# A change to a kernel

A Trainium2 kernel in raw Bass. Each change is traced through the code before it is run; then its result is given, and at the end why.

## The inputs

From the reference program:

~~~python
kernel_name = 'mk_adj_resnorm_d4_adj_r2_c7b944'
~~~

The reference program's inputs, by name, type and shape:

~~~text
x: float32 [4096, 128]
adj: float32 [4096, 4096]
L0_gnn_W_msg: float32 [128, 128]
L0_gnn_b_msg: float32 [128]
L0_gnn_W_ih: float32 [384, 128]
L0_gnn_W_hh: float32 [384, 128]
L0_gnn_b_ih: float32 [384]
L0_gnn_b_hh: float32 [384]
L1_gnn_embed: float32 [128, 128]
L1_gnn_layer: float32 [256, 128]
L1_gnn_embed_bias: float32 [128]
L1_gnn_layer_bias: float32 [128]
L2_gnn_H_v: float32 [128, 1]
L3_gnn_v_node_feats: float32 [4096, 128]
L3_gnn_uv_W1: float32 [128, 128]
L3_gnn_uv_b1: float32 [128]
L3_gnn_uv_W2: float32 [128, 128]
L3_gnn_uv_b2: float32 [128]
L3_gnn_uv_W3: float32 [128, 128]
L3_gnn_uv_b3: float32 [128]
L3_gnn_vu_W1: float32 [128, 128]
L3_gnn_vu_b1: float32 [128]
L3_gnn_vu_W2: float32 [128, 128]
L3_gnn_vu_b2: float32 [128]
L3_gnn_vu_W3: float32 [128, 128]
L3_gnn_vu_b3: float32 [128]
~~~

## The kernel

This version passes the check below. Parts that the changes do not touch are left out, as marked.

~~~python
import concourse.bass as bass
from concourse import mybir
from contextlib import ExitStack
FP32 = mybir.dt.float32
ALU = mybir.AluOpType
ACT = mybir.ActivationFunctionType
AX = mybir.AxisListType
N, F = 4096, 128
P = 128
TILES = N // P
BW = 512
BLOCKS = N // BW
QT = BW // P
CHUNKS = TILES // QT
NEG = -1e9
EPS = 1e-7
MAX_TANH = 1.0 - 1e-6
LN_EPS = 1e-5
SLOPE = 0.01
GRU, HYPER, ATTN, MLP0, ROUNDS = 0, 1, 2, 3, 5
PASSES = MLP0 + ROUNDS
SMALL = {GRU: 6, HYPER: 6, ATTN: 1}
GROUPS, TURN_BUFS = TILES // QT, 4
HALF_ROW = N // 2
LOWEST = -3.0e38
(W_MSG, W_IH, W_HH, W_EMBED, W_TOP, W_BOT, W_UV, W_VU, W_ALL) = (0, 1, 4, 7, 8, 9, 10, 13, 16)
(C_MSG, C_IH, C_HH, C_UV, C_VU, C_ALL) = (0, 1, 4, 7, 9, 11)
R_EMBED, R_LAYER, R_HV, R_UV, R_VU, R_ALL = range(6)
class Steps:
    def __init__(self, engine, sem):
        self.engine, self.sem, self.n = engine, sem, 0
    def count(self, instruction):
        self.n += 1
        instruction.then_inc(self.sem, 1)
    def wait(self):
        self.engine.wait_ge(self.sem, self.n)
    def then(self, instruction):
        self.count(instruction)
        self.wait()
    def restart(self):
        self.engine.sem_clear(self.sem)
        self.n = 0
def small_before(layer, b):
    at = {GRU: 0, HYPER: SMALL[GRU] * BLOCKS, ATTN: (SMALL[GRU] + SMALL[HYPER]) * BLOCKS,
          PASSES - 1: (SMALL[GRU] + SMALL[HYPER] + SMALL[ATTN]) * BLOCKS}[layer]
    return b * SMALL.get(layer, 1) + at
def build(nc, adj, adj_rows, x_nodes, x_feats, weights, columns, rows, out):
    with ExitStack() as ctx:
        def sb(name, *shape):
            return ctx.enter_context(nc.sbuf_tensor(name, [P, *shape], FP32))
        def sem(name):
            return ctx.enter_context(nc.semaphore(name))
        ring = sb("ring", CHUNKS, QT, BW)
        nodes = [sb(f"nodes{i}", TILES, F) for i in range(4)]
        x_in, x_gru, lifted, top_part = nodes
        x_hyper, x_attn = x_gru, lifted
        rounds = [x_attn, x_in, x_gru, x_in, x_gru]
        written = [x_in, x_gru, x_in, x_gru, None]
        xT = sb("xT", N)
        w = sb("w", W_ALL, P)
        cols = sb("cols", C_ALL)
        bias_rz = sb("bias_rz", 2)
        brow = sb("brow", R_ALL, F)
        ident = sb("ident", P)
        ones = sb("ones", P)
        x_sq = sb("x_sq", TILES)
        bias_sq = sb("bias_sq", 2)
        aggT = sb("aggT", BW)
        sqT = sb("sqT", BW)
        t = [sb(f"t{i}", BW) for i in range(6)]
        score_row = xT
        mask = sb("mask", 2, HALF_ROW)
        turned = [sb(f"turned{i}", BW) for i in range(TURN_BUFS)]
        half_max = sb("half_max", 2)
        row_max = sb("row_max", 2, QT)
        minus_max = sb("minus_max", QT)
        half_sum = sb("half_sum", 2, 2, QT)
        stats = sb("stats", QT, 6)
        mv = sb("mv", QT, 2)
# ... lines 80 to 82 left out
        acc = ctx.enter_context(nc.psum_tensor("acc", [P, 2, BW], FP32))
        epi = ctx.enter_context(nc.psum_tensor("epi", [P, 6, BW], FP32))
        e = [epi[:, i, :] for i in range(6)]
        adj_loaded = [sem(f"adj_loaded{c}") for c in range(CHUNKS)]
        adj_used = sem("adj_used")
        params_loaded = sem("params_loaded")
        feats_loaded = sem("feats_loaded")
        consts_ready = sem("consts_ready")
        bias_ready = sem("bias_ready")
        agg_copied = sem("agg_copied")
        mm_done = sem("mm_done")
        act_part = sem("act_part")
        dve_part = sem("dve_part")
# ... lines 96 to 102 left out
        nodes_ready = sem("nodes_ready")
        hidden_lin = sem("hidden_lin")
        score_ready = sem("score_ready")
        masked = sem("masked")
        scaled = sem("scaled")
        logits_ready = sem("logits_ready")
        probs_ready = sem("probs_ready")
        probs_turned = sem("probs_turned")
        turn_copied = sem("turn_copied")
        out_ready, out_stored = sem("out_ready"), sem("out_stored")
        dve_steps, pool_steps = sem("dve_steps"), sem("pool_steps")
        SLOTS = {GRU: 5, HYPER: 2, ATTN: 0}
        def mm_before(p, b):
            per = [SLOTS.get(k, 3) for k in range(PASSES)]
            return b * per[p] + sum(per[:p]) * BLOCKS
        block = ctx.enter_context(nc.Block())
        @block.sync
        def _(sp):
            sp.dma_start(w[:, :, :], weights).then_inc(params_loaded, 16)
            sp.dma_start(cols[:, :], columns).then_inc(params_loaded, 16)
            sp.dma_start(brow[:, :, :].rearrange("p r f -> p (r f)"),
                         rows.to_broadcast([P, R_ALL * F])).then_inc(params_loaded, 16)
            def load(g, b, c, first=False):
                if not first:
                    sp.wait_ge(adj_used, (g - 1) * CHUNKS + c + 1)
                sp.dma_start(ring[:, c, :, :], adj[b, c]).then_inc(adj_loaded[c], 16)
            def load_rows(g, b, c):
                sp.wait_ge(adj_used, (g - 1) * CHUNKS + c + 1)
                sp.dma_start(ring[:, c, :, :].rearrange("p q w -> p (q w)"),
                             adj_rows[b, c // 2, :, c % 2, :]).then_inc(adj_loaded[c], 16)
            sp.dma_start(x_in[:, 0:QT, :], x_nodes[:, 0:QT, :]).then_inc(feats_loaded, 16)
            for c in range(CHUNKS):
                load(0, 0, c, first=True)
                if c == 0:
                    sp.dma_start(x_in[:, QT:, :], x_nodes[:, QT:, :]).then_inc(feats_loaded, 16)
            sp.dma_start(xT[:, :], x_feats).then_inc(feats_loaded, 16)
            for p in range(PASSES):
                with sp.Fori(0 if p else 1, BLOCKS) as b:
                    for c in range(CHUNKS):
                        (load_rows if p == ATTN else load)(b + p * BLOCKS, b, c)
            sp.wait_ge(out_stored, 16 * BLOCKS)
        @block.gpsimd
        def _(pool):
            steps = Steps(pool, pool_steps)
            steps.then(nc.gpsimd.memset(ident[:, :], 0.0))
            nc.gpsimd.affine_select(out=ident[:, :], in_=ident[:, :], compare_op=ALU.not_equal,
                                    fill=1.0, base=0, pattern=[[-1, P]],
                                    channel_multiplier=1).then_inc(consts_ready, 1)
            nc.gpsimd.memset(ones[:, :], 1.0).then_inc(consts_ready, 1)
            def store(b):
                pool.wait_ge(out_ready, b + 1)
                nc.gpsimd.dma_start(out[:, bass.ds(b * QT, QT), :],
                                    top_part[:, bass.ds(b * QT, QT), :]).then_inc(out_stored, 16)
            pool.wait_ge(score_ready, BLOCKS)
            with pool.Fori(0, BLOCKS) as b:
                for k in range(QT):
                    pool.wait_ge(masked, b * QT + (k + 1))
                    half = ring[:, 2 * k + 1, :, :].rearrange("p q w -> p (q w)")
                    nc.gpsimd.tensor_tensor(half, half, score_row[:, HALF_ROW:],
                                            ALU.mult).then_inc(scaled, 1)
            with pool.Fori(0, BLOCKS) as b:
                store(b)
        @block.tensor
        def _(pe):
            def mm(o, lhsT, rhs, start=True, stop=True):
                return nc.tensor.matmul(o, lhsT, rhs, start=start, stop=stop)
            def weight(k):
                return w[:, k, :]
            def gru_msg(b):
                pe.wait_ge(agg_copied, b + 1)
                mm(e[0][:, :], weight(W_MSG), aggT[:, :]).then_inc(mm_done, 1)
            def gru_gates(b):
                pe.wait_ge(act_part, b * 2 + 1)
                feats = xT[:, bass.ds(b * BW, BW)]
                for g in range(2):
                    mm(e[1 + g][:, :], weight(W_IH + g), t[0][:, :], stop=False)
                    mm(e[1 + g][:, :], weight(W_HH + g), feats, start=False)
                mm(e[3][:, :], weight(W_IH + 2), t[0][:, :])
                mm(e[4][:, :], weight(W_HH + 2), feats).then_inc(mm_done, 1)
            def to_nodes(dst, src, done):
                for q in range(QT):
                    last = nc.tensor.transpose(dst[:, q * P:(q + 1) * P],
                                               src[:, q * P:(q + 1) * P], ident[:, :])
                last.then_inc(done, 1)
            def gru_turn(b):
                pe.wait_ge(dve_part, b + 1)
                to_nodes(e[5], t[3], mm_done)
            def gru_turn_back(b):
                pe.wait_ge(ln_out, b + 1)
                to_nodes(e[0], t[4], mm_done)
            def gru_embed(b):
                pe.wait_ge(act_part, b * 2 + 2)
                for k, o in ((W_EMBED, e[1]), (W_TOP, e[2])):
                    for q in range(QT):
                        s = slice(q * P, (q + 1) * P)
                        last = mm(o[:, s], t[5][:, s], weight(k))
                last.then_inc(mm_done, 1)
            def hyper_out(b):
                pe.wait_ge(agg_copied, b + (BLOCKS + 1))
                for q in range(QT):
                    s = slice(q * P, (q + 1) * P)
                    mm(e[0][:, s], aggT[:, s], weight(W_BOT))
                for q in range(QT):
                    last = mm(e[1][:, q:q + 1], sqT[:, q * P:(q + 1) * P], ones[:, 0:1])
                last.then_inc(mm_done, 1)
            def hyper_score(b):
                pe.wait_ge(dve_part, b + (BLOCKS + 1))
                to_nodes(e[2], t[4], mm_done)
            def mlp_slots(r):
                k = (W_UV, W_VU)[r % 2]
                n = r * BLOCKS
                def first(b):
                    pe.wait_ge(agg_copied, b + (MLP0 * BLOCKS + n + 1))
                    mm(e[0][:, :], weight(k), aggT[:, :]).then_inc(mm_done, 1)
                def second(b):
                    pe.wait_ge(dve_part, 2 * b + (2 * BLOCKS + 2 * n + 1))
                    mm(e[1][:, :], weight(k + 1), t[0][:, :]).then_inc(mm_done, 1)
                def third(b):
                    pe.wait_ge(dve_part, 2 * b + (2 * BLOCKS + 2 * n + 2))
                    for q in range(QT):
                        s = slice(q * P, (q + 1) * P)
                        last = mm(e[2][:, s], t[1][:, s], weight(k + 2))
                    last.then_inc(mm_done, 1)
                return {0: first, 2: second, 4: third}
            slots = [{0: gru_msg, 1: gru_gates, 3: gru_turn, 5: gru_turn_back, 6: gru_embed},
                     {0: hyper_out, 6: hyper_score}, {}]
            slots += [mlp_slots(r) for r in range(ROUNDS)]
            def run_slot(p, b, c):
                if c in slots[p]:
                    slots[p][c](b)
            def aggregate(p, value, b, bank, before, first=False):
                g = b + p * BLOCKS
                for c in range(CHUNKS):
                    if p and first:
                        pe.wait_ge(nodes_ready, (p - 1) * BLOCKS + c + 1)
                    pe.wait_ge(adj_loaded[c], g * 16 + 16)
                    for q in range(QT):
                        j = c * QT + q
                        last = mm(acc[:, bank, :], value[:, j, :], ring[:, c, q, :],
                                  start=j == 0, stop=j == TILES - 1)
                    last.then_inc(adj_used, 1)
                    if before:
                        run_slot(*before, c)
            def attend(b, bank):
                def turn(k, g):
                    n = k * GROUPS + g
                    if g % (GROUPS // 2) == 0:
                        pe.wait_ge(probs_ready, b * (2 * QT) + (2 * k + 2 * g // GROUPS + 1))
                    if not (first and n < TURN_BUFS):
                        pe.wait_ge(turn_copied, b * (QT * GROUPS) + (n - TURN_BUFS + 1))
                    row = ring[:, 2 * k:2 * k + 2, :, :].rearrange("p c q w -> p (c q w)")
                    for q in range(QT):
                        j = g * QT + q
                        last = nc.tensor.transpose(e[g % TURN_BUFS][:, q * P:(q + 1) * P],
                                                   row[:, j * P:(j + 1) * P], ident[:, :])
                    last.then_inc(probs_turned, 1)
                def aggregate_group(k, g):
                    n = k * GROUPS + g
                    pe.wait_ge(turn_copied, b * (QT * GROUPS) + (n + 1))
                    for q in range(QT):
                        j = g * QT + q
                        last = mm(acc[:, bank, k * P:(k + 1) * P],
                                  turned[g % TURN_BUFS][:, q * P:(q + 1) * P],
                                  x_hyper[:, j, :], start=j == 0, stop=j == TILES - 1)
                    if g % (GROUPS // 2) == GROUPS // 2 - 1:
                        last.then_inc(adj_used, 1)
                first = isinstance(b, int) and b == 0
                every = [(k, g) for k in range(QT) for g in range(GROUPS)]
                for n, (k, g) in enumerate(every):
                    turn(k, g)
                    if n:
                        aggregate_group(*every[n - 1])
                aggregate_group(*every[-1])
            pe.wait_ge(params_loaded, 48)
            pe.wait_ge(consts_ready, 2)
            pe.wait_ge(feats_loaded, 48)
            for p in range(PASSES):
                value = [x_in, lifted, x_hyper, *rounds][p]
                if p == ATTN:
                    for c in range(CHUNKS):
                        run_slot(HYPER, BLOCKS - 1, c)
                    attend(0, 0)
                    with pe.Fori(0, (BLOCKS - 2) // 2) as i:
                        for k in (1, 2):
                            attend(i * 2 + k, k % 2)
                    attend(BLOCKS - 1, (BLOCKS - 1) % 2)
                    continue
                aggregate(p, value, 0, 0, (p - 1, BLOCKS - 1) if p else None, first=True)
                with pe.Fori(0, (BLOCKS - 2) // 2) as i:
                    for k in (1, 2):
                        aggregate(p, value, i * 2 + k, k % 2, (p, i * 2 + (k - 1)))
                aggregate(p, value, BLOCKS - 1, (BLOCKS - 1) % 2, (p, BLOCKS - 2))
            for c in range(CHUNKS):
                run_slot(PASSES - 1, BLOCKS - 1, c)
        @block.scalar
        def _(act):
            def aggregated(p, b):
                act.wait_ge(adj_used, (b + p * BLOCKS) * CHUNKS + CHUNKS)
            def temps_free(p, b):
                if 0 < p < PASSES - 1:
                    act.wait_ge(nodes_ready, b + p * BLOCKS)
                elif not isinstance(b, int):
                    act.wait_ge(nodes_ready if p == 0 else out_ready, b)
            def small(layer, b, k, func):
                act.wait_ge(small_asked, small_before(layer, b) + k)
                nc.scalar.activation(s_out[:, :], s_in[:, :], func).then_inc(small_done, 1)
            def gru(b):
                aggregated(GRU, b)
                nc.scalar.activation(aggT[:, :], acc[:, b % 2, :], ACT.Copy).then_inc(agg_copied, 1)
                temps_free(GRU, b)
                act.wait_ge(mm_done, mm_before(GRU, b) + 1)
                nc.scalar.activation(t[0][:, :], e[0][:, :], ACT.Relu,
                                     bias=cols[:, C_MSG:C_MSG + 1]).then_inc(act_part, 1)
                act.wait_ge(mm_done, mm_before(GRU, b) + 2)
                for g in range(2):
                    last = nc.scalar.activation(t[1 + g][:, :], e[1 + g][:, :], ACT.Sigmoid,
                                                bias=bias_rz[:, g:g + 1])
                last.then_inc(gate_rz, 1)
                act.wait_ge(gate_lin, b + 1)
                nc.scalar.activation(t[3][:, :], t[1][:, :], ACT.Tanh,
                                     bias=cols[:, C_IH + 2:C_IH + 3]).then_inc(gate_new, 1)
                small(GRU, b, 1, ACT.Sqrt)
                act.wait_ge(ln_out, b + 1)
                nc.scalar.activation(x_gru[:, bass.ds(b * QT, QT), :].rearrange("p q f -> p (q f)"),
                                     t[4][:, :], ACT.Copy)
                act.wait_ge(mm_done, mm_before(GRU, b) + 4)
                nc.scalar.activation(t[5][:, :], e[0][:, :], ACT.Copy).then_inc(act_part, 1)
                act.wait_ge(mm_done, mm_before(GRU, b) + 5)
                nc.scalar.activation(t[0][:, :], e[1][:, :], ACT.Copy).then_inc(w_copied, 1)
                nc.scalar.activation(top_part[:, bass.ds(b * QT, QT), :].rearrange("p q f -> p (q f)"),
                                     e[2][:, :], ACT.Copy).then_inc(top_copied, 1)
                for k, func in enumerate((ACT.Sqrt, ACT.Ln, ACT.Tanh, ACT.Sqrt, ACT.Ln)):
                    small(GRU, b, k + 2, func)
            def hyper(b):
                aggregated(HYPER, b)
                nc.scalar.activation(aggT[:, :], acc[:, b % 2, :], ACT.Copy)
                nc.scalar.activation(sqT[:, :], acc[:, b % 2, :], ACT.Square).then_inc(agg_copied, 1)
                for k, func in enumerate((ACT.Sqrt, ACT.Tanh, ACT.Sqrt, ACT.Ln, ACT.Tanh, ACT.Sqrt)):
                    small(HYPER, b, k + 1, func)
                act.wait_ge(mm_done, mm_before(HYPER, b) + 2)
                nc.scalar.activation(score_row[:, bass.ds(b * BW, BW)], e[2][:, :],
                                     ACT.Copy).then_inc(score_ready, 1)
            def exponentials(b, k, h):
                b, k = (b + 1, 0) if k == QT else (b, k)
                act.wait_ge(logits_ready, b * QT + (k + 1))
                half = ring[:, 2 * k + h, :, :].rearrange("p q w -> p (q w)")
                nc.scalar.activation(half, half, ACT.Exp, bias=minus_max[:, k:k + 1],
                                     accum_out=half_sum[:, b % 2, h, k:k + 1])\
                    .then_inc(probs_ready, 1)
            def attn(b, last=False):
                for k in range(QT):
                    for g in range(GROUPS):
                        act.wait_ge(probs_turned, (b * QT + k) * GROUPS + (g + 1))
                        nc.scalar.activation(turned[g % TURN_BUFS][:, :], e[g % TURN_BUFS][:, :],
                                             ACT.Copy).then_inc(turn_copied, 1)
                        if g in (1, 5) and not (last and k == QT - 1):
                            exponentials(b, k + 1, g // (GROUPS // 2))
                    if k == 1 and not (isinstance(b, int) and b == 0):
                        small(ATTN, b - 1, 1, ACT.Sqrt)
            def mlp(r, b):
                p = MLP0 + r
                aggregated(p, b)
                nc.scalar.activation(aggT[:, :], acc[:, b % 2, :], ACT.Copy).then_inc(agg_copied, 1)
                temps_free(p, b)
                for k in range(2):
                    act.wait_ge(mm_done, mm_before(p, b) + (k + 1))
                    c = (C_UV, C_VU)[r % 2] + k
                    nc.scalar.activation(t[2 + k][:, :], e[k][:, :], ACT.Identity,
                                         bias=cols[:, c:c + 1]).then_inc(hidden_lin, 1)
                if p == PASSES - 1:
                    small(p, b, 1, ACT.Sqrt)
            act.wait_ge(params_loaded, 48)
            act.wait_ge(bias_ready, 1)
            gru(0)
            with act.Fori(1, BLOCKS) as b:
                gru(b)
            with act.Fori(0, BLOCKS) as b:
                hyper(b)
            for h in range(2):
                exponentials(0, 0, h)
            attn(0)
            with act.Fori(1, BLOCKS - 1) as b:
                attn(b)
            attn(BLOCKS - 1, last=True)
            small(ATTN, BLOCKS - 1, 1, ACT.Sqrt)
            for r in range(ROUNDS - 1):
                with act.Fori(0, BLOCKS) as b:
                    mlp(r, b)
            mlp(ROUNDS - 1, 0)
            with act.Fori(1, BLOCKS) as b:
                mlp(ROUNDS - 1, b)
        @block.vector
        def _(dve):
            v = nc.vector
            steps = Steps(dve, dve_steps)
            then = steps.then
            row = [sc[:, k, :] for k in range(24)]
            A, B, C, R, Q = row[:5]
            HALF = slice(0, QT)
            REST = slice(QT, 2 * QT)
            def at(buffer, b):
                return buffer[:, bass.ds(b * QT, QT), :]
            def tiles(x):
                return x[:, :].rearrange("p (q f) -> p q f", q=QT)
            def per_row(x):
                return x.unsqueeze(2).to_broadcast([P, QT, F])
            def per_feature(k):
                return brow[:, k, :].unsqueeze(1).to_broadcast([P, QT, F])
            def tt(o, a, b, op):
                return v.tensor_tensor(o, a, b, op)
            def ts(o, a, s1, s2, op0, op1=None):
                return v.tensor_scalar(o, a, s1, s2, op0, *([op1] if op1 is not None else []))
            def stt(o, a, s, b, op0, op1):
                return v.scalar_tensor_tensor(o, a, s, b, op0, op1)
            def ask(layer, b, k, instruction):
                instruction.then_inc(small_asked, 1)
                dve.wait_ge(small_done, small_before(layer, b) + k)
            def layernorm(y, o, layer, b, k, done):
                for q in range(QT):
                    last = v.bn_stats(stats[:, q, :], y[:, q, :])
                then(last)
                for q in range(QT):
                    last = v.bn_aggr(mv[:, q, :], stats[:, q, :])
                then(last)
                ask(layer, b, k, ts(s_in[:, HALF], mv[:, :, 1], LN_EPS, None, ALU.add))
                then(v.reciprocal(row[5], s_out[:, HALF]))
                for q in range(QT):
                    last = ts(o[:, q, :], y[:, q, :], mv[:, q, 0:1], row[5][:, q:q + 1],
                              ALU.subtract, ALU.mult)
                done(last)
# ... lines 433 to 471 left out
            def moved(y, o, scratch, bias):
                tt(tiles(o), tiles(y), per_row(A), ALU.mult)
                then(tt(tiles(scratch), per_feature(bias), per_row(B), ALU.mult))
                then(tt(o[:, :], o[:, :], scratch[:, :], ALU.add))
            def gru(b):
                feats = xT[:, bass.ds(b * BW, BW)]
                dve.wait_ge(gate_rz, b + 1)
                then(stt(t[1][:, :], e[4][:, :], cols[:, C_HH + 2:C_HH + 3], t[1][:, :],
                         ALU.add, ALU.mult))
                tt(t[1][:, :], t[1][:, :], e[3][:, :], ALU.add).then_inc(gate_lin, 1)
                dve.wait_ge(gate_new, b + 1)
                then(tt(t[1][:, :], feats, t[3][:, :], ALU.subtract))
                then(tt(t[1][:, :], t[1][:, :], t[2][:, :], ALU.mult))
                then(tt(t[1][:, :], t[1][:, :], t[3][:, :], ALU.add))
                tt(t[3][:, :], feats, t[1][:, :], ALU.add).then_inc(dve_part, 1)
                dve.wait_ge(mm_done, mm_before(GRU, b) + 3)
                layernorm(tiles(e[5]), tiles(t[4]), GRU, b, 1, lambda i: i.then_inc(ln_out, 1))
                dve.wait_ge(w_copied, b + 1)
                dve.wait_ge(ln_out, b + 1)
                tt(t[5][:, :], t[4][:, :], t[4][:, :], ALU.mult)
                tt(t[2][:, :], t[0][:, :], t[0][:, :], ALU.mult)
                then(tt(tiles(t[3]), tiles(t[0]), per_feature(R_EMBED), ALU.mult))
                v.tensor_reduce(s_in[:, HALF], tiles(t[5]), AX.X, ALU.add)
                v.tensor_reduce(R, tiles(t[3]), AX.X, ALU.add)
                then(v.tensor_reduce(Q, tiles(t[2]), AX.X, ALU.add))
                v.tensor_copy(x_sq[:, bass.ds(b * QT, QT)], s_in[:, HALF])
                ask(GRU, b, 2, v.tensor_copy(s_in[:, REST], Q))
                norm, root = row[17], row[18]
                ts(norm, s_out[:, HALF], EPS, None, ALU.max)
                then(v.tensor_copy(root, s_out[:, REST]))
                atanh_over(norm, C, GRU, b, 3)
                mobius(t[0], root, 0, GRU, b, 4)
                moved(t[0], t[1], t[2], R_EMBED)
                then(tt(t[2][:, :], t[1][:, :], t[1][:, :], ALU.mult))
                v.tensor_reduce(s_in[:, HALF], tiles(t[2]), AX.X, ALU.add).then_inc(small_asked, 1)
                dve.wait_ge(small_done, small_before(GRU, b) + 5)
                then(ts(norm, s_out[:, HALF], EPS, None, ALU.max))
                atanh_over(norm, C, GRU, b, 6)
                tt(at(lifted, b), tiles(t[1]), per_row(C), ALU.mult).then_inc(nodes_ready, 1)
            def hyper(b):
                dve.wait_ge(mm_done, mm_before(HYPER, b) + 1)
                qa, na, beta, root = row[17], row[18], row[19], row[20]
                v.tensor_copy(qa, e[1][:, 0:QT])
# ... lines 515 to 520 left out
                then(tt(qa, qa, beta, ALU.mult))
                dve.wait_ge(top_copied, b + 1)
                tt(tiles(t[0]), tiles(t[0]), at(top_part, b), ALU.add)
                then(tt(qa, qa, beta, ALU.mult))
# ... lines 525 to 536 left out
                layernorm(tiles(t[1]), tiles(t[2]), HYPER, b, 6, then)
                v.tensor_copy(at(x_hyper, b), tiles(t[2])).then_inc(nodes_ready, 1)
                then(tt(tiles(t[3]), tiles(t[2]), per_feature(R_HV), ALU.mult))
                then(v.tensor_reduce(row[0], tiles(t[3]), AX.X, ALU.add))
                v.tensor_copy(tiles(t[4]), per_row(row[0])).then_inc(dve_part, 1)
            def logits(b, k):
                for h in (1, 0):
                    dve.wait_ge(adj_loaded[2 * k + h], b * 16 + (ATTN * BLOCKS + 1) * 16)
                    half = ring[:, 2 * k + h, :, :].rearrange("p q w -> p (q w)")
                    got = ts(mask[:, h, :], half, 0.0, NEG, ALU.is_equal, ALU.mult)
                    if h:
                        got.then_inc(masked, 1)
                    else:
                        then(got)
                        then(tt(half, half, score_row[:, 0:HALF_ROW], ALU.mult))
                top = row_max[:, b % 2, k:k + 1]
                for h in range(2):
                    half = ring[:, 2 * k + h, :, :].rearrange("p q w -> p (q w)")
                    then(v.tensor_tensor_reduce(
                        out=half, in0=half, in1=mask[:, h, :], scale=1.0, scalar=LOWEST,
                        op0=ALU.add, op1=ALU.max, accum_out=half_max[:, h:h + 1]))
                    if h == 0:
                        dve.wait_ge(scaled, b * QT + (k + 1))
                        then(ts(top, half_max[:, 0:1], 1.0, None, ALU.mult))
                then(ts(top, half_max[:, 1:2], half_max[:, 0:1], None, ALU.max))
                ts(minus_max[:, k:k + 1], row_max[:, b % 2, k:k + 1], -1.0, None,
                   ALU.mult).then_inc(logits_ready, 1)
            def attn_norm(b):
                dve.wait_ge(adj_used, b * CHUNKS + (ATTN * BLOCKS + 1) * CHUNKS)
                total, neighbours = row[17], row[18]
                then(tt(total, half_sum[:, b % 2, 0, :], half_sum[:, b % 2, 1, :], ALU.add))
                ts(neighbours, row_max[:, b % 2, :], NEG, None, ALU.is_gt)
                then(v.reciprocal(total, total))
                then(tt(total, total, neighbours, ALU.mult))
                then(tt(tiles(t[3]), tiles(acc[:, b % 2, :]), per_row(total), ALU.mult))
                tt(tiles(t[3]), tiles(t[3]), at(x_hyper, b), ALU.add).then_inc(agg_copied, 1)
                dve.wait_ge(agg_copied, b + (ATTN * BLOCKS + 1))
                layernorm(tiles(t[3]), at(x_attn, b), ATTN, b, 1,
                          lambda i: i.then_inc(nodes_ready, 1))
            def attn(b, before=None):
                for k in range(QT):
                    logits(b, k)
                    if k == 2 and before is not None:
                        attn_norm(before)
            def leaky(o, x):
                return stt(o, x, SLOPE, x, ALU.mult, ALU.max)
            def mlp(r, b):
                p = MLP0 + r
                for k in range(2):
                    dve.wait_ge(hidden_lin, 2 * b + (2 * r * BLOCKS + k + 1))
                    leaky(t[k][:, :], t[2 + k][:, :]).then_inc(dve_part, 1)
                dve.wait_ge(mm_done, mm_before(p, b) + 3)
                then(tt(tiles(t[4]), tiles(e[2]), per_feature((R_UV, R_VU)[r % 2]), ALU.add))
                if p < PASSES - 1:
                    leaky(at(written[r], b), tiles(t[4])).then_inc(nodes_ready, 1)
                else:
                    then(leaky(t[5][:, :], t[4][:, :]))
                    then(tt(tiles(t[5]), tiles(t[5]), at(x_attn, b), ALU.add))
                    layernorm(tiles(t[5]), at(top_part, b), p, b, 1,
                              lambda i: i.then_inc(out_ready, 1))
            dve.wait_ge(params_loaded, 48)
            v.tensor_tensor(bias_rz[:, :], cols[:, C_IH:C_IH + 2], cols[:, C_HH:C_HH + 2], ALU.add)
            v.memset(s_in[:, :], 1.0)
            for k, r in enumerate((R_EMBED, R_LAYER)):
                then(tt(t[k][:, 0:F], brow[:, r, :], brow[:, r, :], ALU.mult))
                last = v.tensor_reduce(bias_sq[:, k:k + 1], t[k][:, 0:F], AX.X, ALU.add)
            last.then_inc(bias_ready, 1)
            dve.wait_ge(bias_ready, 1)
            dve.wait_ge(feats_loaded, 48)
            with dve.Fori(0, BLOCKS) as b:
                steps.restart()
                gru(b)
            with dve.Fori(0, BLOCKS) as b:
                steps.restart()
                hyper(b)
            dve.wait_ge(score_ready, BLOCKS)
            steps.restart()
            attn(0)
            with dve.Fori(1, BLOCKS) as b:
                steps.restart()
                attn(b, b - 1)
            steps.restart()
            attn_norm(BLOCKS - 1)
            for r in range(ROUNDS):
                with dve.Fori(0, BLOCKS) as b:
                    steps.restart()
                    mlp(r, b)
def kernel(x, adj, L0_gnn_W_msg, L0_gnn_b_msg, L0_gnn_W_ih, L0_gnn_W_hh, L0_gnn_b_ih, L0_gnn_b_hh,
           L1_gnn_embed, L1_gnn_layer, L1_gnn_embed_bias, L1_gnn_layer_bias, L2_gnn_H_v,
           L3_gnn_v_node_feats, L3_gnn_uv_W1, L3_gnn_uv_b1, L3_gnn_uv_W2, L3_gnn_uv_b2,
           L3_gnn_uv_W3, L3_gnn_uv_b3, L3_gnn_vu_W1, L3_gnn_vu_b1, L3_gnn_vu_W2, L3_gnn_vu_b2,
           L3_gnn_vu_W3, L3_gnn_vu_b3):
    import numpy as np
    import concourse.bacc as bacc
    from concourse.bass_utils import run_bass_kernel_spmd
    def a(v):
        return np.asarray(v)
    adj_blocks = a(adj).reshape(BLOCKS, BW, CHUNKS, QT, P).transpose(0, 2, 4, 3, 1)
    adj_rows = a(adj).reshape(BLOCKS, QT, P, 2, HALF_ROW)
    xs = a(x)
    weights = np.concatenate(
        [a(L0_gnn_W_msg).T, a(L0_gnn_W_ih).T, a(L0_gnn_W_hh).T, a(L1_gnn_embed),
         a(L1_gnn_layer)[:F], a(L1_gnn_layer)[F:], a(L3_gnn_uv_W1), a(L3_gnn_uv_W2),
         a(L3_gnn_uv_W3), a(L3_gnn_vu_W1), a(L3_gnn_vu_W2), a(L3_gnn_vu_W3)], axis=1)
    columns = np.stack(
        [a(L0_gnn_b_msg), *a(L0_gnn_b_ih).reshape(3, F), *a(L0_gnn_b_hh).reshape(3, F),
         a(L3_gnn_uv_b1), a(L3_gnn_uv_b2), a(L3_gnn_vu_b1), a(L3_gnn_vu_b2)], axis=1)
    rows = np.concatenate([a(L1_gnn_embed_bias), a(L1_gnn_layer_bias), a(L2_gnn_H_v)[:, 0],
                           a(L3_gnn_uv_b3), a(L3_gnn_vu_b3)])[None, :]
    arrays = {
        "adj": adj_blocks, "adj_rows": adj_rows, "x_nodes": xs.reshape(TILES, P, F).transpose(1, 0, 2),
        "x_feats": xs.T, "weights": weights.reshape(F, W_ALL, P), "columns": columns, "rows": rows,
    }
    arrays = {f"in_{k}": np.ascontiguousarray(v) for k, v in arrays.items()}
    nc = bacc.Bacc("TRN2", target_bir_lowering=False, num_devices=1)
    args = [nc.dram_tensor(k, v.shape, FP32, kind="ExternalInput").ap() for k, v in arrays.items()]
    args.append(nc.dram_tensor("out", (P, TILES, F), FP32, kind="ExternalOutput").ap())
    build(nc, *args)
    r = run_bass_kernel_spmd(nc, [arrays], core_ids=[0])
    return np.ascontiguousarray(np.asarray(r.results[0]["out"]).transpose(1, 0, 2)).reshape(N, F)
~~~

## The check

Each version is built for the chip and then run in the instruction-level simulator with its race detector on. The run must end, and the outputs must be finite and agree with the reference within bounds. A version can fail by a data race, a semaphore race, a deadlock, NaN or inf, wrong values, a read of memory that it has not written, or a refusal by the build. The simulator fills memory that was never written with NaN and refuses most reads of bytes that still belong to an earlier tile.

## Change 1, to the kernel above

~~~diff
--- before.py
+++ after.py
@@ -2,6 +2,7 @@
 from concourse import mybir
 from contextlib import ExitStack
 FP32 = mybir.dt.float32
+FP32R = mybir.dt.float32r
 ALU = mybir.AluOpType
 ACT = mybir.ActivationFunctionType
 AX = mybir.AxisListType
@@ -23,6 +24,8 @@
 GROUPS, TURN_BUFS = TILES // QT, 4
 HALF_ROW = N // 2
 LOWEST = -3.0e38
+HALF_QT, PART_BUFS = QT // 2, 4
+ACT_STAGES, DVE_STAGES = {1: 0, 2: 1, 4: 2, 6: 3}, {2: 0, 4: 1, 6: 2}
 (W_MSG, W_IH, W_HH, W_EMBED, W_TOP, W_BOT, W_UV, W_VU, W_ALL) = (0, 1, 4, 7, 8, 9, 10, 13, 16)
 (C_MSG, C_IH, C_HH, C_UV, C_VU, C_ALL) = (0, 1, 4, 7, 9, 11)
 R_EMBED, R_LAYER, R_HV, R_UV, R_VU, R_ALL = range(6)
@@ -51,12 +54,30 @@
         def sem(name):
             return ctx.enter_context(nc.semaphore(name))
         ring = sb("ring", CHUNKS, QT, BW)
-        nodes = [sb(f"nodes{i}", TILES, F) for i in range(4)]
-        x_in, x_gru, lifted, top_part = nodes
-        x_hyper, x_attn = x_gru, lifted
-        rounds = [x_attn, x_in, x_gru, x_in, x_gru]
-        written = [x_in, x_gru, x_in, x_gru, None]
-        xT = sb("xT", N)
+        def sb_at(name, *shape):
+            tensor = sb(name, *shape)
+            size = 4
+            for n in shape:
+                size *= n
+            return tensor, nc.sbuf_base - size
+        x_in, x_in_at = sb_at("x_in", TILES, F)
+        x_gru, x_gru_at = sb_at("x_gru", TILES, F)
+        x_hyper = x_gru
+        lifted = sb("lifted", TILES, F)
+        x_attn = lifted
+        top_part, top_part_at = sb_at("top_part", TILES, F)
+        xT, xT_at = sb_at("xT", N)
+        work, work_at = sb_at("work", 4, HALF_ROW)
+        def over(name, offset, *shape):
+            return nc.alloc_sbuf_tensor_at(name, [P, *shape], FP32R, offset=offset)
+        split = [(over("value_hi0", x_in_at, TILES, F), over("value_lo0", top_part_at, TILES, F)),
+                 (over("value_hi1", x_gru_at, TILES, F), over("value_lo1", xT_at, TILES, F))]
+        part_size = 4 * HALF_QT * BW
+        adj_hi = [over(f"adj_hi{i}", work_at + i * part_size, HALF_QT, BW)
+                  for i in range(PART_BUFS)]
+        adj_lo = [over(f"adj_lo{i}", work_at + (PART_BUFS + i) * part_size, HALF_QT, BW)
+                  for i in range(PART_BUFS)]
+        result = x_gru
         w = sb("w", W_ALL, P)
         cols = sb("cols", C_ALL)
         bias_rz = sb("bias_rz", 2)
@@ -69,8 +90,8 @@
         sqT = sb("sqT", BW)
         t = [sb(f"t{i}", BW) for i in range(6)]
         score_row = xT
-        mask = sb("mask", 2, HALF_ROW)
-        turned = [sb(f"turned{i}", BW) for i in range(TURN_BUFS)]
+        mask = work[:, 0:2, :]
+        turned = [work[:, 2 + i // QT, (i % QT) * BW:(i % QT + 1) * BW] for i in range(TURN_BUFS)]
         half_max = sb("half_max", 2)
         row_max = sb("row_max", 2, QT)
         minus_max = sb("minus_max", QT)
@@ -86,7 +107,7 @@
         adj_loaded = [sem(f"adj_loaded{c}") for c in range(CHUNKS)]
         adj_used = sem("adj_used")
         params_loaded = sem("params_loaded")
-        feats_loaded = sem("feats_loaded")
+        nodes_loaded, feats_loaded = sem("nodes_loaded"), sem("feats_loaded")
         consts_ready = sem("consts_ready")
         bias_ready = sem("bias_ready")
         agg_copied = sem("agg_copied")
@@ -109,6 +130,8 @@
         probs_ready = sem("probs_ready")
         probs_turned = sem("probs_turned")
         turn_copied = sem("turn_copied")
+        hi_ready = sem("hi_ready")
+        lo_ready = sem("lo_ready")
         out_ready, out_stored = sem("out_ready"), sem("out_stored")
         dve_steps, pool_steps = sem("dve_steps"), sem("pool_steps")
         SLOTS = {GRU: 5, HYPER: 2, ATTN: 0}
@@ -126,20 +149,29 @@
                 if not first:
                     sp.wait_ge(adj_used, (g - 1) * CHUNKS + c + 1)
                 sp.dma_start(ring[:, c, :, :], adj[b, c]).then_inc(adj_loaded[c], 16)
+            def load_again(r, b, c):
+                sp.wait_ge(lo_ready, ((b + r * BLOCKS - 1) * CHUNKS + c + 1) * 2)
+                sp.dma_start(ring[:, c, :, :], adj[b, c]).then_inc(adj_loaded[c], 16)
             def load_rows(g, b, c):
                 sp.wait_ge(adj_used, (g - 1) * CHUNKS + c + 1)
                 sp.dma_start(ring[:, c, :, :].rearrange("p q w -> p (q w)"),
                              adj_rows[b, c // 2, :, c % 2, :]).then_inc(adj_loaded[c], 16)
-            sp.dma_start(x_in[:, 0:QT, :], x_nodes[:, 0:QT, :]).then_inc(feats_loaded, 16)
+            sp.dma_start(x_in[:, 0:QT, :], x_nodes[:, 0:QT, :]).then_inc(nodes_loaded, 16)
             for c in range(CHUNKS):
                 load(0, 0, c, first=True)
                 if c == 0:
-                    sp.dma_start(x_in[:, QT:, :], x_nodes[:, QT:, :]).then_inc(feats_loaded, 16)
+                    sp.dma_start(x_in[:, QT:, :], x_nodes[:, QT:, :]).then_inc(nodes_loaded, 16)
             sp.dma_start(xT[:, :], x_feats).then_inc(feats_loaded, 16)
-            for p in range(PASSES):
+            for p in range(MLP0):
                 with sp.Fori(0 if p else 1, BLOCKS) as b:
                     for c in range(CHUNKS):
                         (load_rows if p == ATTN else load)(b + p * BLOCKS, b, c)
+            for c in range(CHUNKS):
+                load(MLP0 * BLOCKS, 0, c)
+            for r in range(ROUNDS):
+                with sp.Fori(0 if r else 1, BLOCKS) as b:
+                    for c in range(CHUNKS):
+                        load_again(r, b, c)
             sp.wait_ge(out_stored, 16 * BLOCKS)
         @block.gpsimd
         def _(pool):
@@ -152,7 +184,7 @@
             def store(b):
                 pool.wait_ge(out_ready, b + 1)
                 nc.gpsimd.dma_start(out[:, bass.ds(b * QT, QT), :],
-                                    top_part[:, bass.ds(b * QT, QT), :]).then_inc(out_stored, 16)
+                                    result[:, bass.ds(b * QT, QT), :]).then_inc(out_stored, 16)
             pool.wait_ge(score_ready, BLOCKS)
             with pool.Fori(0, BLOCKS) as b:
                 for k in range(QT):
@@ -243,6 +275,26 @@
                     last.then_inc(adj_used, 1)
                     if before:
                         run_slot(*before, c)
+            def aggregate_split(r, b, bank, before, first=False):
+                g = b + (MLP0 + r) * BLOCKS
+                hi, lo = split[r % 2]
+                for c in range(CHUNKS):
+                    if first:
+                        pe.wait_ge(nodes_ready, (MLP0 + r - 1) * BLOCKS + c + 1)
+                    for h in range(2):
+                        pe.wait_ge(lo_ready, ((b + r * BLOCKS) * CHUNKS + c) * 2 + (h + 1))
+                        slot = (2 * c + h) % PART_BUFS
+                        for q in range(HALF_QT):
+                            j = c * QT + h * HALF_QT + q
+                            mm(acc[:, bank, :], hi[:, j, :], adj_hi[slot][:, q, :],
+                               start=j == 0, stop=False)
+                            mm(acc[:, bank, :], hi[:, j, :], adj_lo[slot][:, q, :],
+                               start=False, stop=False)
+                            last = mm(acc[:, bank, :], lo[:, j, :], adj_hi[slot][:, q, :],
+                                      start=False, stop=j == TILES - 1)
+                    last.then_inc(adj_used, 1)
+                    if before:
+                        run_slot(*before, c)
             def attend(b, bank):
                 def turn(k, g):
                     n = k * GROUPS + g
@@ -275,9 +327,9 @@
                 aggregate_group(*every[-1])
             pe.wait_ge(params_loaded, 48)
             pe.wait_ge(consts_ready, 2)
-            pe.wait_ge(feats_loaded, 48)
+            pe.wait_ge(nodes_loaded, 32)
+            pe.wait_ge(feats_loaded, 16)
             for p in range(PASSES):
-                value = [x_in, lifted, x_hyper, *rounds][p]
                 if p == ATTN:
                     for c in range(CHUNKS):
                         run_slot(HYPER, BLOCKS - 1, c)
@@ -287,11 +339,16 @@
                             attend(i * 2 + k, k % 2)
                     attend(BLOCKS - 1, (BLOCKS - 1) % 2)
                     continue
-                aggregate(p, value, 0, 0, (p - 1, BLOCKS - 1) if p else None, first=True)
+                def one(b, bank, before, first=False):
+                    if p < ATTN:
+                        aggregate(p, (x_in, lifted)[p], b, bank, before, first)
+                    else:
+                        aggregate_split(p - MLP0, b, bank, before, first)
+                one(0, 0, (p - 1, BLOCKS - 1) if p else None, first=True)
                 with pe.Fori(0, (BLOCKS - 2) // 2) as i:
                     for k in (1, 2):
-                        aggregate(p, value, i * 2 + k, k % 2, (p, i * 2 + (k - 1)))
-                aggregate(p, value, BLOCKS - 1, (BLOCKS - 1) % 2, (p, BLOCKS - 2))
+                        one(i * 2 + k, k % 2, (p, i * 2 + (k - 1)))
+                one(BLOCKS - 1, (BLOCKS - 1) % 2, (p, BLOCKS - 2))
             for c in range(CHUNKS):
                 run_slot(PASSES - 1, BLOCKS - 1, c)
         @block.scalar
@@ -359,18 +416,31 @@
                             exponentials(b, k + 1, g // (GROUPS // 2))
                     if k == 1 and not (isinstance(b, int) and b == 0):
                         small(ATTN, b - 1, 1, ACT.Sqrt)
-            def mlp(r, b):
+            def mlp(r, b, stage):
                 p = MLP0 + r
-                aggregated(p, b)
-                nc.scalar.activation(aggT[:, :], acc[:, b % 2, :], ACT.Copy).then_inc(agg_copied, 1)
-                temps_free(p, b)
-                for k in range(2):
+                if stage == 0:
+                    aggregated(p, b)
+                    nc.scalar.activation(aggT[:, :], acc[:, b % 2, :],
+                                         ACT.Copy).then_inc(agg_copied, 1)
+                    temps_free(p, b)
+                elif stage < 3:
+                    k = stage - 1
                     act.wait_ge(mm_done, mm_before(p, b) + (k + 1))
                     c = (C_UV, C_VU)[r % 2] + k
                     nc.scalar.activation(t[2 + k][:, :], e[k][:, :], ACT.Identity,
                                          bias=cols[:, c:c + 1]).then_inc(hidden_lin, 1)
-                if p == PASSES - 1:
+                elif p == PASSES - 1:
                     small(p, b, 1, ACT.Sqrt)
+            def round_hi(r, b, before):
+                for c in range(CHUNKS):
+                    act.wait_ge(adj_loaded[c], b * 16 + ((MLP0 + r) * BLOCKS + 1) * 16)
+                    act.wait_ge(adj_used, (b + (MLP0 + r) * BLOCKS) * CHUNKS + (c - 1))
+                    for h in range(2):
+                        part = slice(h * HALF_QT, (h + 1) * HALF_QT)
+                        nc.scalar.activation(adj_hi[(2 * c + h) % PART_BUFS][:, :, :],
+                                             ring[:, c, part, :], ACT.Copy).then_inc(hi_ready, 1)
+                    if c in ACT_STAGES:
+                        before(ACT_STAGES[c])
             act.wait_ge(params_loaded, 48)
             act.wait_ge(bias_ready, 1)
             gru(0)
@@ -384,13 +454,21 @@
             with act.Fori(1, BLOCKS - 1) as b:
                 attn(b)
             attn(BLOCKS - 1, last=True)
-            small(ATTN, BLOCKS - 1, 1, ACT.Sqrt)
-            for r in range(ROUNDS - 1):
-                with act.Fori(0, BLOCKS) as b:
-                    mlp(r, b)
-            mlp(ROUNDS - 1, 0)
-            with act.Fori(1, BLOCKS) as b:
-                mlp(ROUNDS - 1, b)
+            act.wait_ge(adj_used, MLP0 * BLOCKS * CHUNKS)
+            for r in range(ROUNDS):
+                if r == 0:
+                    round_hi(0, 0, lambda n: small(ATTN, BLOCKS - 1, 1, ACT.Sqrt) if n == 0 else None)
+                else:
+                    round_hi(r, 0, lambda n: mlp(r - 1, BLOCKS - 1, n))
+                if r < ROUNDS - 1:
+                    with act.Fori(1, BLOCKS) as b:
+                        round_hi(r, b, lambda n: mlp(r, b - 1, n))
+                else:
+                    round_hi(r, 1, lambda n: mlp(r, 0, n))
+                    with act.Fori(2, BLOCKS) as b:
+                        round_hi(r, b, lambda n: mlp(r, b - 1, n))
+            for stage in range(4):
+                mlp(ROUNDS - 1, BLOCKS - 1, stage)
         @block.vector
         def _(dve):
             v = nc.vector
@@ -561,6 +639,11 @@
                 then(ts(top, half_max[:, 1:2], half_max[:, 0:1], None, ALU.max))
                 ts(minus_max[:, k:k + 1], row_max[:, b % 2, k:k + 1], -1.0, None,
                    ALU.mult).then_inc(logits_ready, 1)
+            def split_value(r, b, x):
+                hi, lo = split[r % 2]
+                then(v.tensor_copy(at(hi, b), tiles(x)))
+                tt(at(lo, b), tiles(x), at(hi, b).bitcast(FP32),
+                   ALU.subtract).then_inc(nodes_ready, 1)
             def attn_norm(b):
                 dve.wait_ge(adj_used, b * CHUNKS + (ATTN * BLOCKS + 1) * CHUNKS)
                 total, neighbours = row[17], row[18]
@@ -571,8 +654,9 @@
                 then(tt(tiles(t[3]), tiles(acc[:, b % 2, :]), per_row(total), ALU.mult))
                 tt(tiles(t[3]), tiles(t[3]), at(x_hyper, b), ALU.add).then_inc(agg_copied, 1)
                 dve.wait_ge(agg_copied, b + (ATTN * BLOCKS + 1))
-                layernorm(tiles(t[3]), at(x_attn, b), ATTN, b, 1,
-                          lambda i: i.then_inc(nodes_ready, 1))
+                layernorm(tiles(t[3]), tiles(t[5]), ATTN, b, 1, then)
+                v.tensor_copy(at(x_attn, b), tiles(t[5]))
+                split_value(0, b, t[5])
             def attn(b, before=None):
                 for k in range(QT):
                     logits(b, k)
@@ -580,20 +664,32 @@
                         attn_norm(before)
             def leaky(o, x):
                 return stt(o, x, SLOPE, x, ALU.mult, ALU.max)
-            def mlp(r, b):
+            def mlp(r, b, stage):
                 p = MLP0 + r
-                for k in range(2):
-                    dve.wait_ge(hidden_lin, 2 * b + (2 * r * BLOCKS + k + 1))
-                    leaky(t[k][:, :], t[2 + k][:, :]).then_inc(dve_part, 1)
+                if stage < 2:
+                    dve.wait_ge(hidden_lin, 2 * b + (2 * r * BLOCKS + stage + 1))
+                    leaky(t[stage][:, :], t[2 + stage][:, :]).then_inc(dve_part, 1)
+                    return
                 dve.wait_ge(mm_done, mm_before(p, b) + 3)
                 then(tt(tiles(t[4]), tiles(e[2]), per_feature((R_UV, R_VU)[r % 2]), ALU.add))
+                then(leaky(t[5][:, :], t[4][:, :]))
                 if p < PASSES - 1:
-                    leaky(at(written[r], b), tiles(t[4])).then_inc(nodes_ready, 1)
+                    split_value(r + 1, b, t[5])
                 else:
-                    then(leaky(t[5][:, :], t[4][:, :]))
                     then(tt(tiles(t[5]), tiles(t[5]), at(x_attn, b), ALU.add))
-                    layernorm(tiles(t[5]), at(top_part, b), p, b, 1,
+                    layernorm(tiles(t[5]), at(result, b), p, b, 1,
                               lambda i: i.then_inc(out_ready, 1))
+            def subtract_hi(r, b, before):
+                for c in range(CHUNKS):
+                    for h in range(2):
+                        n = 2 * c + h
+                        part = slice(h * HALF_QT, (h + 1) * HALF_QT)
+                        dve.wait_ge(hi_ready, (b + r * BLOCKS) * (2 * CHUNKS) + (n + 1))
+                        tt(adj_lo[n % PART_BUFS][:, :, :], ring[:, c, part, :],
+                           adj_hi[n % PART_BUFS][:, :, :].bitcast(FP32),
+                           ALU.subtract).then_inc(lo_ready, 1)
+                    if c in DVE_STAGES:
+                        before(DVE_STAGES[c])
             dve.wait_ge(params_loaded, 48)
             v.tensor_tensor(bias_rz[:, :], cols[:, C_IH:C_IH + 2], cols[:, C_HH:C_HH + 2], ALU.add)
             v.memset(s_in[:, :], 1.0)
@@ -602,7 +698,7 @@
                 last = v.tensor_reduce(bias_sq[:, k:k + 1], t[k][:, 0:F], AX.X, ALU.add)
             last.then_inc(bias_ready, 1)
             dve.wait_ge(bias_ready, 1)
-            dve.wait_ge(feats_loaded, 48)
+            dve.wait_ge(feats_loaded, 16)
             with dve.Fori(0, BLOCKS) as b:
                 steps.restart()
                 gru(b)
@@ -615,12 +711,18 @@
             with dve.Fori(1, BLOCKS) as b:
                 steps.restart()
                 attn(b, b - 1)
+            for r in range(ROUNDS):
+                steps.restart()
+                if r == 0:
+                    subtract_hi(0, 0, lambda n: attn_norm(BLOCKS - 1) if n == 0 else None)
+                else:
+                    subtract_hi(r, 0, lambda n: mlp(r - 1, BLOCKS - 1, n))
+                with dve.Fori(1, BLOCKS) as b:
+                    steps.restart()
+                    subtract_hi(r, b, lambda n: mlp(r, b - 1, n))
             steps.restart()
-            attn_norm(BLOCKS - 1)
-            for r in range(ROUNDS):
-                with dve.Fori(0, BLOCKS) as b:
-                    steps.restart()
-                    mlp(r, b)
+            for stage in range(3):
+                mlp(ROUNDS - 1, BLOCKS - 1, stage)
 def kernel(x, adj, L0_gnn_W_msg, L0_gnn_b_msg, L0_gnn_W_ih, L0_gnn_W_hh, L0_gnn_b_ih, L0_gnn_b_hh,
            L1_gnn_embed, L1_gnn_layer, L1_gnn_embed_bias, L1_gnn_layer_bias, L2_gnn_H_v,
            L3_gnn_v_node_feats, L3_gnn_uv_W1, L3_gnn_uv_b1, L3_gnn_uv_W2, L3_gnn_uv_b2,
~~~

### Trace

1. The diff in order.
   - Constants: FP32R, `HALF_QT = 2`, `PART_BUFS = 4`, `ACT_STAGES = {1: 0, 2: 1, 4: 2, 6: 3}`, `DVE_STAGES = {2: 0, 4: 1, 6: 2}`.
   - SBUF: `work` replaces `mask` and the `turned` buffers. FP32R tensors are laid over `x_in`, `top_part`, `x_gru`, `xT` and `work`.
   - Semaphores: `nodes_loaded` is split from `feats_loaded`; `hi_ready` and `lo_ready` are new.
   - Sync: `load_again` is released by `lo_ready`; the first reload of the MLP passes waits on `adj_used`.
   - Pool: `store` reads `result`, which is `x_gru`.
   - Tensor: `aggregate_split` issues three matmuls per tile into `acc`.
   - Scalar: `mlp` is cut into four stages run inside `round_hi`; the last `small(ATTN, ...)` moves in there too.
   - Vector: `split_value` is new, `attn_norm` goes through `t[5]`, `mlp` has three stages run inside `subtract_hi`, and the last `attn_norm` moves in there.

2. Space, in bytes per partition. `ring` 65536, the four node buffers 65536, `xT` 16384, `work` 32768 and `w` 8192 make 188416. `brow` 3072, `ident` and `ones` 1024, `aggT` and `sqT` 4096 and `t` 12288 bring 208896. The small printed tensors add under 500, and the partly unprinted `sc`, `s_in`, `s_out` look like about 450. The sum is near 209800, against about 208 KiB = 212992 usable as the Trainium skill's SBUF page gives it. It appears to fit by about 3 KiB.

3. Do the overlays stay inside their hosts? `part_size` is 4·2·512 = 4096, so eight parts fill 32768, exactly `work`. `adj_hi` covers `work[:, 0:2]` (the mask), and `adj_lo` 0 and 1 cover the `turned` row. Each value overlay is 16384 bytes, the size of its host.

4. Do the overlays destroy live data?
   - `split[0]` takes `x_in` and `top_part`, first written by `attn_norm(0)`. The GRU pass has finished with `x_in`, and the Vector engine itself read `top_part` in `hyper`.
   - `split[1]` takes `x_gru` and `xT`, written from `mlp(0, b)` stage 2. That follows a wait on `mm_done` for a third matmul, which the Tensor engine issues after all of attention.
   - `adj_hi` over the mask follows `act.wait_ge(adj_used, MLP0 * BLOCKS * CHUNKS)`, that is 192, the end of attention. `adj_lo` follows `hi_ready`, which follows the same wait.

5. Operands. The FP32R halves are written by an activation Copy, a `tensor_copy` and a subtract whose outputs are FP32R tensors; the Vector engine reads them back with `bitcast(FP32)`. All are in SBUF, and the matmuls write PSUM. `split_value` waits through `then` before reading `hi`. Nothing is read before its writer here.

6. Accumulation and bank reuse. The group in `acc` opens with `start=j == 0` and closes on `lo` at j = 31. Could `aggregate_split(0, 0)` overwrite bank 0 while `attn_norm(6)` reads it? The first matmul waits `lo_ready >= 1`, and the Vector engine issues that increment only after the loop holding `attn(7, 6)`. The read is earlier in its stream and is followed by waited steps, so the order holds.

7. Reload of `ring`. `load(24, 0, c)` waits `adj_used >= 184 + c + 1`, met by attention block 7. `round_hi(0, 0)` waits `adj_loaded[c] >= (3·8 + 1)·16 = 400`, which is 25 loads of 16. For r = 0, b = 1, c = 0, `load_again` waits `lo_ready >= 16·1 - 14 = 2`, computed as (0·8 + 0 + 1)·2 with b - 1 = 0. The two halves of that chunk have then been read by the Vector engine, and the Scalar engine's reads precede them through `hi_ready`.

8. The first MLP round on the Scalar engine, by hand. After attention, `round_hi(0, 0, ...)` runs.
   - c = 0: wait `adj_used >= 191`, two Copies, `hi_ready` = 2.
   - c = 1: wait `adj_used >= 192`, two Copies, `hi_ready` = 4.
   - c = 1 is a key of `ACT_STAGES` with value 0, so `before(0)` runs `small(ATTN, BLOCKS - 1, 1, ACT.Sqrt)`, which begins `act.wait_ge(small_asked, small_before(layer, b) + k)`.
   - `small_before(ATTN, 7)` is 7·1 + (6 + 6)·8 = 103, so the wait is for 104.

9. Who makes the 104th increment? GRU and HYPER account for 96 by the `SMALL` table that the passing code satisfies. `attn(b, b - 1)` for b = 1..7 runs `attn_norm(0)` to `attn_norm(6)`, one `ask` each, which makes 103. The 104th comes only from the `ask` in `layernorm` inside `attn_norm(7)`.

10. Where does `attn_norm(7)` now sit on the Vector engine? It sits in `subtract_hi(0, 0, lambda n: attn_norm(BLOCKS - 1) if n == 0 else None)`.
   - c = 0 takes n = 0, 1 and needs `hi_ready` 1 and 2. c = 1 takes n = 2, 3 and needs 3 and 4. All four arrive.
   - `before` is reached only for c in `DVE_STAGES`, whose first key is 2, and the call stands after the h loop.
   - c = 2, h = 0 has n = 4: `dve.wait_ge(hi_ready, (b + r * BLOCKS) * (2 * CHUNKS) + (n + 1))` asks for 5.

11. Can `hi_ready` reach 5? Only `round_hi` increments it, and the fifth is the Scalar engine's c = 2 Copy, behind the `small` wait of step 8. So the Scalar engine waits for `small_asked` 104, which lies behind the Vector wait for `hi_ready` 5, which lies behind the Scalar wait. No other engine increments either semaphore, and each wait stands in its own engine's instruction stream, so later work there cannot pass it. The cycle closes on every schedule.

12. What do the others do? The Tensor engine can consume c = 0 and c = 1 with `lo_ready` 4, then stops at c = 2 on `lo_ready` 5. Its `nodes_ready` waits for c = 0..2 (17, 18, 19) are met by earlier norms. Sync stops on later `lo_ready` values, and Pool on `out_ready`.

13. The same stages in later trips, for contrast. `mlp` stage 0 on the Scalar engine at c = 1 waits only for the previous block's aggregate and `temps_free`, not for a request from the current `subtract_hi`. Stage 3 at c = 6 waits for an `ask` issued after the Vector engine's c = 6 subtract, whose halves are already copied. Those pairings run; only the moved attention norm pairs c = 1 with c = 2.

14. Weighing: space, overlays, bank reuse and reload closed. Steps 8 to 11 give a circular wait with fixed counts, independent of timing, before any MLP output exists. Forecast: the build goes through, attention ends, and the run then stops with the Scalar and Vector engines waiting on each other.

Verdict before the run: it deadlocks (chance of passing: 3 in 100).

### Result

The version deadlocked.

~~~text
DeadlockException: Deadlock detected!
simulate(): machine quiescent with 42 timeline(s) still parked — deadlock:
  core 0 I-2929: parked on SemWait { wait: SyncWait { sync_type: semaphore, id: 136, ant_name: Some("lo_ready"), wait_mode: sem_ge_imm, wait_value: Some(5), wait_reg: None }, receive_overhead_ns: 29 }
  core 0 I-6733: parked on SemWait { wait: SyncWait { sync_type: semaphore, id: 124, ant_name: Some("small_asked"), wait_mode: sem_ge_imm, wait_value: Some(104), wait_reg: None }, receive_overhead_ns: 8 }
  core 0 I-8109: parked on SemWait { wait: SyncWait { sync_type: semaphore, id: 135, ant_name: Some("hi_ready"), wait_mode: sem_ge_imm, wait_value: Some(5), wait_reg: None }, receive_overhead_ns: 7 }
~~~

## Trying a fix

Steps 8 to 11 found this. I-6733 is the Scalar wait for `small_asked` 104 after c = 1, and I-8109 is the Vector wait for `hi_ready` 5. I-2929, at `lo_ready` 5, is the Tensor wait of step 12. Moving the Scalar call to stage 1, after the c = 2 Copies, breaks the cycle.

~~~diff
--- before.py
+++ after.py
@@ -458,5 +458,5 @@
             for r in range(ROUNDS):
                 if r == 0:
-                    round_hi(0, 0, lambda n: small(ATTN, BLOCKS - 1, 1, ACT.Sqrt) if n == 0 else None)
+                    round_hi(0, 0, lambda n: small(ATTN, BLOCKS - 1, 1, ACT.Sqrt) if n == 1 else None)
                 else:
                     round_hi(r, 0, lambda n: mlp(r - 1, BLOCKS - 1, n))
~~~

The Scalar engine issues `hi_ready` 5 and 6 before it waits for 104. Its c = 2 Copies need `adj_used` 193, which the Tensor engine gives from `lo_ready` 2. The Vector engine then reaches `attn_norm(7)` and asks. `nodes_ready` 24 is first needed at c = 7. Semaphore totals and space stay as they were. The later stages pair up by count, so the remaining risk is a race or a numeric fault in the MLP rounds, which the deadlock kept from finishing. Chance of passing: 85 in 100.

The patched version passed the check.

The run confirms the forecast: the patched version ends with correct values and no race in the simulator, though it was not run on a chip. The patch cures the fault and adds no semaphore or wait. It gives up no part of the change; the Scalar engine's wait for the request and its Sqrt merely stand one chunk later, behind the c = 2 Copies. By the code, `n == 2` would break the cycle too: the Copies up to c = 4 need `adj_used` 195, which the Tensor engine gives from `lo_ready` 6, and the Vector engine makes that before `attn_norm(7)`. At `n == 3` the cycle would close again, because the c = 5 Copies need `adj_used` 196 and so `lo_ready` 8, which stands behind `attn_norm(7)`. No run tested either place.

## Why change 1 failed

The rule comes from the code: a wait must not stand ahead of an increment that its own release depends on. Before the change, `small(ATTN, BLOCKS - 1, 1, ACT.Sqrt)` and `attn_norm(BLOCKS - 1)` both stood right after attention, with no `hi_ready` exchange around them. A chip would hang too: the Trainium skill's page on debugging hangs names unsatisfiable semaphore waits as a cause (not run on a chip).

The trace in hindsight. The forecast was right, and steps 8 to 11 decided it. Step 12 foresaw the Tensor engine's stop as well. One number in step 2 is false: `R_ALL` is 5, so `brow` takes 5·128·4 = 2560 bytes, not 3072, and the subtotal is 208384, not 208896; the finding that it fits stands, with 512 bytes more to spare. Step 2's "look like about 450" rested on left-out declarations; the result settles it only in that the kernel was built and ran. Steps 3 to 7 on overlays and reloads, and step 13 on later trips, are supported in the simulator by the patched version, which changes only where the Scalar engine's `small` stands.

To carry over. When straight-line engine programs are cut into stages and interleaved with a producer and consumer loop, pair each moved wait with its increment and check at which loop trip each side stands. Here a wait placed after c = 1 on one engine was for a request made only after c = 2 on the other.
